# A change to a kernel

A Trainium2 kernel in raw Bass. Each change is traced through the code before it is run; then its result is given, and at the end why.

## The inputs

From the reference program:

~~~python
kernel_name = 'mk_decoder_preln_d2_seqx_r4_569f78'
~~~

The reference program's inputs, by name, type and shape:

~~~text
x: float32 [8, 256, 256]
ctx_2048: float32 [8, 256, 512]
mask_BxS2_fk1: float32 [8, 256]
mask_BxS2_if0: int32 [8, 256]
L0_attn_W_alpha_w: float32 [256, 256]
L0_attn_W_alpha_b: float32 [256]
L0_attn_W_B_w: float32 [256, 256]
L0_attn_W_B_b: float32 [256]
L0_attn_W_C_w: float32 [256, 256]
L0_attn_W_C_b: float32 [256]
L0_attn_D_param: float32 [256]
L0_attn_ln_w: float32 [256]
L0_attn_ln_b: float32 [256]
L0_xattn_W_src: float32 [512, 512]
L0_xattn_b_src: float32 [512]
L0_xattn_W_tgt: float32 [256, 256]
L0_xattn_b_tgt: float32 [256]
L0_xattn_W_out: float32 [256, 512]
L0_xattn_b_out: float32 [256]
L0_ffn_Wg: float32 [256, 8]
L0_ffn_W1: float32 [8, 256, 352]
L0_ffn_W2: float32 [8, 256, 352]
L0_ffn_W3: float32 [8, 352, 256]
L0_ffn_Ws1: float32 [256, 704]
L0_ffn_Ws2: float32 [256, 704]
L0_ffn_Ws3: float32 [704, 256]
L1_attn_W_query: float32 [16, 256, 16]
L1_attn_W_key: float32 [16, 256, 16]
L1_attn_W_val: float32 [16, 256, 16]
L1_attn_W_out: float32 [16, 16, 256]
L1_xattn_W_in: float32 [256, 256]
L1_xattn_b_in: float32 [256]
L1_xattn_g_res: float32 [256]
L1_xattn_g_init: float32 [512]
L1_ffn_clip_x: float32 [1]
L1_ffn_clip_down: float32 [1]
L1_ffn_w_gate: float32 [704, 256]
L1_ffn_w_up: float32 [704, 256]
L1_ffn_w_down: float32 [256, 704]
~~~

## The kernel

This version passes the check below. Parts that the changes do not touch are left out, as marked.

~~~python
from contextlib import ExitStack
import numpy as np
import concourse.bass as bass
from concourse import mybir
F32, F16, BF16, I32 = mybir.dt.float32, mybir.dt.float16, mybir.dt.bfloat16, mybir.dt.int32
ALU = mybir.AluOpType
ACT = mybir.ActivationFunctionType
AX = mybir.AxisListType.X
ds = bass.ds
P = 128
B, S, D, CD = 8, 256, 256, 512
T = B * S
NT = T // P
BLK = 512
NB = T // BLK
TB = BLK // P
KD, KC = D // P, CD // P
E, H = 8, 352
# ... lines 19 to 24 left out
WS = 64.0
# ... lines 26 to 34 left out
NEW = 2 * KD * H + NHC * D
# ... lines 36 to 40 left out
    off, _, m = SW[name]
# ... lines 42 to 44 left out
def wait(eng, sem, count):
    if not (isinstance(count, int) and count <= 0):
        eng.wait_ge(sem, count)
# ... lines 48 to 52 left out
def prepare(nc, k, a):
    with ExitStack() as ctx:
# ... lines 55 to 57 left out
        high = ctx.enter_context(nc.semaphore("w_high"))
        low = ctx.enter_context(nc.semaphore("w_low"))
        made = ctx.enter_context(nc.semaphore("const_made"))
        block = ctx.enter_context(nc.Block())
# ... lines 62 to 64 left out
        def _(sp):
            for lo, hi, piece_in in zip(cuts, cuts[1:], w_in):
                sp.dma_start(stage[:, lo:hi], a["sw"][:, lo:hi]).then_inc(piece_in, 16)
            sp.dma_start(k.X[:], a["x"].rearrange("(n p) d -> p n d", p=P)).then_inc(x_in, 16)
            sp.dma_start(k.vec[:], a["vec"]).then_inc(x_in, 16)
            for r in range(6):
                sp.dma_start(k.rows[:, r, :], a["rows"][r:r + 1, :].to_broadcast([P, D])).then_inc(x_in, 16)
            sp.wait_ge(x_in, 16 * 8)
        @block.scalar
        def _(act):
            for i, (lo, hi) in enumerate(zip(cuts, cuts[1:])):
                act.wait_ge(w_in[i], 16)
                nc.scalar.activation(k.sw[0][:, lo:hi], stage[:, lo:hi], ACT.Copy, scale=WS).then_inc(high, 1)
        @block.vector
        def _(dve):
            nc.vector.memset(k.ones[:], 1.0)
            nc.vector.memset(k.ones16[:], 1.0)
            for i, (lo, hi) in enumerate(zip(cuts, cuts[1:])):
                dve.wait_ge(high, i + 1)
                nc.vector.scalar_tensor_tensor(k.sw[1][:, lo:hi], stage[:, lo:hi], WS, k.sw[0][:, lo:hi],
                                               ALU.mult, ALU.subtract).then_inc(low, 1)
        @block.gpsimd
        def _(pool):
            nc.gpsimd.memset(k.ident[:], 0.0).then_inc(made, 1)
            nc.gpsimd.memset(k.half[:], -0.5).then_inc(made, 1)
            pool.wait_ge(made, 1)
            nc.gpsimd.affine_select(out=k.ident[:], in_=k.ident[:], compare_op=ALU.not_equal, fill=1.0,
                                    base=0, pattern=[[-1, P]], channel_multiplier=1).then_inc(made, 1)
            pool.wait_ge(made, 3)
            nc.gpsimd.tensor_copy(k.identb[:], k.ident[:]).then_inc(made, 1)
def layer_stats(nc, k, tag, ctx, second):
    sem = lambda n: ctx.enter_context(nc.semaphore(f"{tag}_{n}"))
# ... lines 97 to 103 left out
    def pool_part(pool):
        step = [0]
# ... lines 106 to 121 left out
def normalise(nc, k, tag, second=False, w=None, b=None):
    with ExitStack() as ctx:
        sem = lambda n: ctx.enter_context(nc.semaphore(f"{tag}_{n}"))
        xn = ctx.enter_context(nc.sbuf_tensor(f"{tag}_xn", [P, NT, D], F32))
        full = ctx.enter_context(nc.sbuf_tensor(f"{tag}_full", [P, 2, KD, BLK], F32))
        dve_stats, pool_stats = layer_stats(nc, k, tag, ctx, second)
        s_xn, s_turned, s_full, s_high, s_low = sem("xn"), sem("turned"), sem("full"), sem("high"), sem("low")
        block = ctx.enter_context(nc.Block())
# ... lines 130 to 141 left out
        def _(pool):
            pool_stats(pool)
# ... lines 144 to 155 left out
        def _(act):
            for i in range(NB):
                if i >= 2:
                    act.wait_ge(s_low, i - 1)
                for c in range(KD):
                    act.wait_ge(s_turned, KD * i + c + 1)
                    nc.scalar.activation(full[:, i % 2, c, :], k.ps[:, 2 * (i % 2) + c, :], ACT.Identity,
                                         scale=1.0 if w is None else k.vec[:, w + c:w + c + 1],
# ... lines 164 to 166 left out
def ssm(nc, k):
    with ExitStack() as ctx:
        sb = lambda n, s, d=F32: ctx.enter_context(nc.sbuf_tensor("ssm_" + n, s, d))
        sem = lambda n: ctx.enter_context(nc.semaphore("ssm_" + n))
# ... lines 171 to 173 left out
        s_au, s_evac, s_scan, s_high, s_low = sem("au"), sem("evac"), sem("scan"), sem("high"), sem("low")
        s_y, s_n1, s_x, s_res = sem("y"), sem("n1"), sem("x"), sem("res")
        block = ctx.enter_context(nc.Block())
# ... lines 177 to 211 left out
        def _(act):
            with act.Fori(0, NB) as i:
                for m, (_, bias, fn, dst) in enumerate(AU):
                    for c in range(KD):
                        act.wait_ge(s_au, 4 * i + 2 * m + c + 1)
                        nc.scalar.activation(dst[:, c, ds(i * BLK, BLK)], k.ps[:, 2 * m + c, :], fn,
                                             scale=1.0 / WS, bias=k.vec[:, bias + c:bias + c + 1]).then_inc(s_evac, 1)
        @block.gpsimd
        def _(pool):
            with pool.Fori(0, NB) as i:
                cols = ds(i * BLK, BLK)
                pool.wait_ge(s_scan, 4 * i + 4)
                nc.gpsimd.tensor_copy(h_split[0][:, :, cols], h[:, :, cols]).then_inc(s_high, 1)
                pool.wait_ge(s_high, i + 1)
                nc.gpsimd.tensor_tensor(h_split[1][:, :, cols], h[:, :, cols], h_split[0][:, :, cols],
                                        ALU.subtract).then_inc(s_low, 1)
        @block.vector
        def _(dve):
            def scans(i):
                dve.wait_ge(s_evac, 4 * i + 4)
                for c in range(KD):
                    for b in range(BLK // S):
                        cols = ds(i * BLK + b * S, S)
                        nc.vector.tensor_tensor_scan(h[:, c, cols], alpha[:, c, cols], u[:, c, cols], 0.0,
                                                     ALU.mult, ALU.add).then_inc(s_scan, 1)
            def residual(i):
                for j in range(TB):
                    t = ds(i * TB + j, 1)
                    n = i * TB + j
                    nc.vector.tensor_scalar(res[:, 0, :], k.X[:, t, :], k.mv[:, t, 0], k.r1[:, t],
                                            ALU.subtract, ALU.mult).then_inc(s_res, 1)
# ... lines 243 to 245 left out
                    nc.vector.tensor_tensor(res[:, 0, :], res[:, 1, :], k.X[:, ds(n, 1), :], ALU.add).then_inc(s_res, 1)
                    dve.wait_ge(s_res, 4 * n + 3)
                    nc.vector.tensor_tensor(res[:, 1, :], res[:, 0, :], k.rows[:, R_BC, :], ALU.add).then_inc(s_res, 1)
                    dve.wait_ge(s_res, 4 * n + 4)
                    dve.wait_ge(s_y, n + 1)
                    nc.vector.scalar_tensor_tensor(k.X[:, ds(n, 1), :], k.ps[:, 4 + j, 0:D], 1.0 / WS, res[:, 1, :],
                                                   ALU.mult, ALU.add).then_inc(s_x, 1)
                    dve.wait_ge(s_x, n + 1)
            scans(0)
            with dve.Fori(1, NB) as i:
                scans(i)
                residual(i - 1)
            residual(NB - 1)
def three_pass(nc, out, stationary, moving, first=True, last=True):
    for n, (ps, pm) in enumerate(PASSES):
# ... lines 261 to 267 stand in the diff
        ctx_in = sb("ctx_in", [P, 2, KC, BLK])
        ctx_h, ctx_l = sb("ctx_h", [P, 2, KC, BLK], F16), sb("ctx_l", [P, 2, KC, BLK], F16)
        mask_row = sb("mask_row", [P, T])
        biased = sb("biased", [P, 2, BLK])
        masked = sb("masked", [P, 2, BLK])
        qk_h, qk_l = sb("qk_h", [P, 4, BLK], F16), sb("qk_l", [P, 4, BLK], F16)
        vtmp = sb("vtmp", [P, 2, D])
        negm = sb("negm", [B, S])
        negh = sb("negh", [B, S], F16)
        s_ctx = [sem("ctx0"), sem("ctx1")]
# ... lines 278 to 284 stand in the diff
        def _(sp):
            sp.dma_start(negm[:], a["mask"]).then_inc(s_mask, 16)
            sp.dma_start(k.mask_col[:], a["maskT"]).then_inc(s_mask, 16)
            sp.dma_start(mask_row[:], a["mask"].rearrange("(o b) s -> o (b s)", o=1).to_broadcast([P, T])).then_inc(s_mask, 16)
            for i in range(2):
                sp.dma_start(ctx_in[:, i], a["ctxT"][:, :, i * BLK:(i + 1) * BLK]).then_inc(s_ctx[i], 16)
            for i in range(2, NB):
                sp.wait_ge(s_cl, i - 1)
                sp.dma_start(ctx_in[:, i % 2], a["ctxT"][:, :, i * BLK:(i + 1) * BLK]).then_inc(s_ctx[i % 2], 16)
            sp.wait_ge(s_neg, 2)
            sp.dma_start(k.negmask, negh[:]).then_inc(s_negout, 16)
            sp.wait_ge(s_negout, 16)
        @block.tensor
        def _(pe):
            def two_blocks(ii):
                for s in range(2):
                    i = 2 * ii + s
                    for m, (name, c, _) in enumerate(UNITS):
                        if m == 2:
                            pe.wait_ge(s_cl, i + 1)
                        wait(pe, s_biased, 4 * i + m - 1)
                        for kc in range(KD if name == "tgt" else KC):
                            src = (lambda p: k.nT[p][:, kc, ds(i * BLK, BLK)]) if name == "tgt" else \
                                  (lambda p: (ctx_h, ctx_l)[p][:, s, kc, :])
                            mm = three_pass(nc, k.ps[:, m % 2, :], lambda p: weight(k, name, kc, p)[:, c * P:(c + 1) * P],
                                            src, kc == 0, kc == (KD if name == "tgt" else KC) - 1)
# ... lines 311 to 324 left out
        def _(act):
# ... lines 326 to 346 left out
            for m in range(4):
                act.wait_ge(s_out[m], 32 * NB)
        @block.vector
        def _(dve):
            dve.wait_ge(s_mask, 48)
            nc.vector.tensor_scalar(negm[:], negm[:], 0.0, NEG, ALU.is_equal, ALU.mult).then_inc(s_neg, 1)
            dve.wait_ge(s_neg, 1)
            nc.vector.tensor_copy(negh[:], negm[:]).then_inc(s_neg, 1)
            for i in range(NB):
                for m in range(4):
                    n = 4 * i + m
                    dve.wait_ge(s_biased, n + 1)
                    if n >= 2:
                        dve.wait_ge(s_low, n - 1)
                    nc.vector.tensor_tensor(masked[:, n % 2, :], biased[:, n % 2, :], mask_row[:, i * BLK:(i + 1) * BLK],
                                            ALU.mult).then_inc(s_masked, 1)
                for j in range(TB):
                    n = TB * i + j
                    dve.wait_ge(s_v, n + 1)
                    if n >= 2:
                        dve.wait_ge(s_vm, n - 1)
                    nc.vector.scalar_tensor_tensor(vtmp[:, n % 2, :], k.ps[:, 2 + j % 2, 0:D], 1.0 / WS, k.rows[:, R_BV, :],
                                                   ALU.mult, ALU.add).then_inc(s_vt, 1)
                    dve.wait_ge(s_xb, n + 1)
                    dve.wait_ge(s_o, n + 1)
                    nc.vector.scalar_tensor_tensor(k.X[:, n, :], k.ps[:, 4 + j % 2, 0:D], 1.0 / WS, k.X[:, n, :],
# ... lines 373 to 378 stand in the diff
                for j in range(TB):
                    n = TB * i + j
                    nc.gpsimd.tensor_tensor(k.X[:, n, :], k.X[:, n, :], k.rows[:, R_BO, :], ALU.add).then_inc(s_xb, 1)
                for m in range(4):
                    n = 4 * i + m
                    pool.wait_ge(s_high, n + 1)
                    nc.gpsimd.tensor_tensor(qk_l[:, m, :], masked[:, n % 2, :], qk_h[:, m, :], ALU.subtract).then_inc(s_low, 1)
                for j in range(TB):
# ... lines 387 to 614 stand in the diff
        def _(pe):
            def one_block(i):
                for m, (name, c) in enumerate((("q", 0), ("q", 1), ("k", 0), ("k", 1))):
                    wait(pe, s_low, 4 * i)
                    for kc in range(KD):
                        mm = three_pass(nc, k.ps[:, m, :], lambda p: weight(k, name, kc, p)[:, c * P:(c + 1) * P],
                                        lambda p: k.nT[p][:, kc, ds(i * BLK, BLK)], kc == 0, kc == KD - 1)
                    mm.then_inc(s_qk, 1)
                for j in range(TB):
                    wait(pe, s_vout, TB * i)
                    for kc in range(KD):
                        mm = three_pass(nc, k.ps[:, 4 + j, 0:D], lambda p: k.nT[p][:, kc, ds(i * BLK + j * P, P)],
                                        lambda p: weight(k, "v", kc, p), kc == 0, kc == KD - 1)
                    mm.then_inc(s_v, 1)
            peeled(pe, NB, one_block)
        @block.scalar
        def _(act):
            def one_block(i):
                for m in range(4):
                    act.wait_ge(s_qk, 4 * i + m + 1)
                    wait(act, s_out[m], 32 * i)
                    nc.scalar.activation(qk_h[:, m, :], k.ps[:, m, :], ACT.Copy, scale=1.0 / WS).then_inc(s_high, 1)
                for j in range(TB):
                    act.wait_ge(s_v, TB * i + j + 1)
                    nc.scalar.activation(k.V[:, ds(i * TB + j, 1), :], k.ps[:, 4 + j, 0:D], ACT.Copy,
                                         scale=1.0 / WS).then_inc(s_vout, 1)
            peeled(act, NB, one_block)
        @block.vector
        def _(dve):
            with dve.Fori(0, NB) as i:
                for m in range(4):
# ... lines 646 to 651 stand in the diff
                for m in range(4):
                    sp.wait_ge(s_low, 4 * i + m + 1)
                    for p, part in enumerate((qk_h, qk_l)):
                        sp.dma_start(k.mqk[m // 2, p, (m % 2) * P:(m % 2 + 1) * P, ds(i * BLK, BLK)],
                                     part[:, m, :]).then_inc(s_out[m], 16)
            for m in range(4):
                sp.wait_ge(s_out[m], 32 * NB)
def route(nc, k):
    with ExitStack() as ctx:
        sb = lambda n, s, d=F32: ctx.enter_context(nc.sbuf_tensor("rt_" + n, s, d))
        sem = lambda n: ctx.enter_context(nc.semaphore("rt_" + n))
        L, m1, d, ex = sb("L", [P, NT, E]), sb("m1", [P, NT]), sb("d", [P, NT, E]), sb("ex", [P, NT, E])
        gt, eq, rank = sb("gt", [P, NT, E, E]), sb("eq", [P, NT, E, E]), sb("rank", [P, NT, E])
        before = sb("before", [P, E, E])
        s_l, s_step, s_ex, s_before = sem("logits"), sem("step"), sem("ex"), sem("before")
        block = ctx.enter_context(nc.Block())
        @block.gpsimd
        def _(pool):
            nc.gpsimd.memset(before[:], 1.0).then_inc(s_before, 1)
            pool.wait_ge(s_before, 1)
            nc.gpsimd.affine_select(out=before[:], in_=before[:], compare_op=ALU.is_gt, fill=0.0, base=0,
                                    pattern=[[1, E], [-1, E]], channel_multiplier=0).then_inc(s_before, 1)
        @block.tensor
        def _(pe):
            for t in range(NT):
                for kc in range(KD):
                    mm = three_pass(nc, k.ps[:, 0, t * E:(t + 1) * E], lambda p: k.nT[p][:, kc, t * P:(t + 1) * P],
                                    lambda p: weight(k, "g", kc, p), kc == 0, kc == KD - 1)
            mm.then_inc(s_l, 1)
        @block.scalar
        def _(act):
            act.wait_ge(s_step, 3)
            nc.scalar.activation(ex[:], d[:], ACT.Exp).then_inc(s_ex, 1)
        @block.vector
        def _(dve):
            step = [0]
# ... lines 688 to 713 left out
def expert_ffn(nc, k, a):
    NS = NB * EA
    with ExitStack() as ctx:
        sb = lambda n, s, d=F32: ctx.enter_context(nc.sbuf_tensor("ex_" + n, s, d))
        sem = lambda n: ctx.enter_context(nc.semaphore("ex_" + n))
# ... lines 719 to 722 left out
        s_gu, s_gate, s_hid, s_high, s_low, s_y, s_x = (sem(n) for n in ("gu", "gate", "hid", "high", "low", "y", "x"))
        s_win, s_wh, s_wl = [sem("win0"), sem("win1")], sem("wh"), sem("wl")
        block = ctx.enter_context(nc.Block())
        @block.sync
        def _(sp):
            def load(e, s):
                sp.dma_start(stage[:, s, :], a["mw"][:, ds(e * NEW, NEW)]).then_inc(s_win[s], 16)
            load(0, 0)
            load(1, 1)
            with sp.Fori(1, EA // 2) as i:
                for s in range(2):
                    sp.wait_ge(s_wl, 2 * i + s - 1)
                    load(2 * i + s, s)
        @block.tensor
        def _(pe):
            def gate_up(n, s):
                e, cols = n // NB, (n % NB) * BLK
                slot = (e % 2) * NEW
                if not isinstance(n, int):
                    e, cols, slot = pe.snap(e), pe.snap(cols), pe.snap(slot)
# ... lines 743 to 751 left out
            def down(n, s):
                slot = ((n // NB) % 2) * NEW
                if not isinstance(n, int):
                    slot = pe.snap(slot)
# ... lines 756 to 801 left out
        def _(pool):
            with pool.Fori(0, NS // 2) as i:
                for s in range(2):
                    for c, (_, w) in enumerate(HCH):
                        pool.wait_ge(s_high, 2 * NHC * i + NHC * s + c + 1)
                        nc.gpsimd.tensor_tensor(hl[0:w, s, c, :], hid[0:w, (s + c) % 2, :], hh[0:w, s, c, :],
                                                ALU.subtract).then_inc(s_low, 1)
        @block.vector
        def _(dve):
# ... lines 811 to 814 left out
            def hidden(n, s):
                for c, (_, w) in enumerate(HCH):
                    q = (s + c) % 2
                    wait(dve, s_low, NHC * n + c - 1)
                    dve.wait_ge(s_gate, NHC * n + c + 1)
                    nc.vector.tensor_tensor(hid[0:w, q, :], k.ps[0:w, 2 * q + 1, :], gate[0:w, q, :], ALU.mult).then_inc(s_hid, 1)
            def add(n, e, b):
                for j in range(TB):
                    t = b * TB + j
                    dve.wait_ge(s_y, TB * n + j + 1)
                    nc.vector.scalar_tensor_tensor(k.X[:, t, :], k.ps[:, 4 + j, 0:D], k.wexp[:, t, ds(e, 1)],
                                                   k.X[:, t, :], ALU.mult, ALU.add).then_inc(s_x, 1)
            def expert(e, s, last=False):
                for b in range(NB):
                    n = NB * e + b
                    if not (last and b == NB - 1):
                        hidden(n + 1, (b + 1) % 2)
                    add(n, e, b)
                    if b == 1 and not last:
                        split(e + 1, 1 - s)
            split(0, 0)
            hidden(0, 0)
            expert(0, 0)
            with dve.Fori(0, EA // 2 - 1) as i:
                expert(2 * i + 1, 1)
                expert(2 * i + 2, 0)
# ... lines 841 to 856 stand in the diff
        sb = lambda n, s, d=F32: ctx.enter_context(nc.sbuf_tensor("dp_" + n, s, d))
        sem = lambda n: ctx.enter_context(nc.semaphore("dp_" + n))
        patch_i, patch = sb("patch_i", [B, S], I32), sb("patch", [B, S])
        ends, neg = sb("ends", [B, S]), sb("neg", [B, S])
        ones, iota = sb("ones", [P, S]), sb("iota", [P, S])
        endT, qcol = sb("endT", [P, KD, B]), sb("qcol", [P, KD])
        hit = sb("hit", [P, 2, 2, S], BF16)
        mark, plug = sb("mark", [P, S]), sb("plug", [P, S])
        dist, M = sb("dist", [P, 2, S]), sb("M", [P, 2, 2, S])
        cx, junk = sb("cx", [P, NT, CD]), sb("junk", [P, CD])
        ss, u = sb("ss", [P, NT]), sb("u", [P, NT, D])
        s_patch, s_cx, s_step, s_turn, s_ss, s_rs = (sem(n) for n in ("patch", "cx", "step", "turn", "ss", "rs"))
        s_hit, s_cnt, s_arg, s_M, s_u, s_y, s_x, s_bin, s_mark = (sem(n) for n in ("hit", "cnt", "arg", "M", "u", "y", "x", "bin", "mark"))
        block = ctx.enter_context(nc.Block())
        @block.sync
        def _(sp):
            sp.dma_start(patch_i[:], a["patch"]).then_inc(s_patch, 16)
            sp.dma_start(cx[:], a["ctx"].rearrange("(n p) d -> p n d", p=P)).then_inc(s_cx, 16)
# ... lines 875 to 887 left out
        def _(pool):
            step = [0]
# ... lines 890 to 900 left out
        def _(dve):
            step = [0]
# ... lines 903 to 979 left out
def add(nc, k, dve, b, s_y, s_x, s_bin):
# ... lines 981 to 987 left out
def quant_ffn(nc, k, a, out):
    NQ = len(QCH)
    RMAX = bass.bass_isa.ReduceOp.max
    with ExitStack() as outer:
# ... lines 992 to 1001 left out
        with ExitStack() as ctx:
            sb = lambda n, s, d=F32: ctx.enter_context(nc.sbuf_tensor("q1_" + n, s, d))
            sem = lambda n: ctx.enter_context(nc.semaphore("q1_" + n))
# ... lines 1005 to 1030 left out
            def _(pool):
                pool_stats(pool)
                pool.wait_ge(s_pmax, 1)
                nc.gpsimd.partition_all_reduce(gmax[:, 0:1], pmax[:], P, RMAX).then_inc(s_gmax, 1)
            @block.scalar
            def _(act):
                act.wait_ge(s_w, 64)
                nc.scalar.activation(clip[:], clip[:], ACT.Sigmoid).then_inc(s_sig, 1)
                for n, (_, w_in, w_out, dst) in enumerate(TURNS):
                    act.wait_ge(s_tw, n + 1)
                    nc.scalar.activation(dst, k.ps[0:w_out if n >= 4 * NQ else P, n % 4, 0:P if n >= 4 * NQ else w_in],
                                         ACT.Copy).then_inc(s_evac, 1)
# ... lines 1043 to 1104 left out
        with ExitStack() as ctx:
            sem = lambda n: ctx.enter_context(nc.semaphore("q2_" + n))
            gate = ctx.enter_context(nc.sbuf_tensor("q2_gate", [P, 2, BLK], F32))
# ... lines 1108 to 1122 left out
            def _(act):
                def one_block(i):
                    for c, (lo, w) in enumerate(QCH):
                        act.wait_ge(s_gu, NQ * i + c + 1)
                        wait(act, s_h, NQ * i + c - 1)
                        nc.scalar.activation(gate[0:w, c % 2, :], k.ps[0:w, 2 * (c % 2), :], ACT.Silu,
                                             scale=wsc[0:w, c:c + 1]).then_inc(s_gate, 1)
                peeled(act, NB, one_block)
# ... lines 1131 to 1142 left out
        with ExitStack() as ctx:
            sem = lambda n: ctx.enter_context(nc.semaphore("q3_" + n))
            pmax = ctx.enter_context(nc.sbuf_tensor("q3_pmax", [P, 1], F32))
            hq = ctx.enter_context(nc.sbuf_tensor("q3_hq", [P, NQ, T], BF16))
# ... lines 1147 to 1151 left out
            def _(pool):
                pool.wait_ge(s_pmax, 1)
                nc.gpsimd.partition_all_reduce(gmax[:, 1:2], pmax[:], P, RMAX).then_inc(s_gmax, 1)
# ... lines 1155 to 1180 left out
            def _(act):
                for i in range(NB):
                    for c, (lo, w) in enumerate(QCH):
                        act.wait_ge(s_clip, NQ * i + c + 1)
                        nc.scalar.activation(hq[0:w, c, i * BLK:(i + 1) * BLK], hF[0:w, c, i * BLK:(i + 1) * BLK], ACT.Copy,
                                             bias=-MAGIC).then_inc(s_hq, 1)
# ... lines 1187 to 1197 left out
            def _(sp):
                o = out.rearrange("(n p) d -> p n d", p=P)
                for i in range(NB):
                    sp.wait_ge(s_res, TB * (i + 1))
                    sp.dma_start(o[:, i * TB:(i + 1) * TB, :], y[:, i * TB:(i + 1) * TB, :]).then_inc(s_out, 16)
                sp.wait_ge(s_out, 16 * NB)
def build(nc, a, out, stop=None):
    with ExitStack() as ctx:
        def sb(name, shape, dt=F32):
            return ctx.enter_context(nc.sbuf_tensor(name, shape, dt))
        k = Shared()
        k.X = sb("X", [P, NT, D])
        k.nT = [sb("nT_high", [P, KD, T], F16), sb("nT_low", [P, KD, T], F16)]
        k.sw = [sb("sw_high", [P, NSW], F16), sb("sw_low", [P, NSW], F16)]
        k.ident, k.identb = sb("ident", [P, P]), sb("identb", [P, P], BF16)
        k.half, k.ones = sb("half", [P, NT]), sb("ones", [P, 32])
        k.ones16 = sb("ones16", [P, P], BF16)
        k.st, k.mv = sb("st", [P, NT, 6]), sb("mv", [P, NT, 2])
        k.r1, k.fac = sb("r1", [P, NT]), sb("fac", [P, NT])
        k.V = sb("V", [P, NT, D])
        k.mask_col, k.wexp = sb("mask_col", [P, NT]), sb("wexp", [P, NT, EA])
        dram = lambda n, s, d: nc.dram_tensor(n, s, d, kind="Internal").ap()
        k.xqk, k.mqk = dram("xqk", (2, 2, D, T), F16), dram("mqk", (2, 2, D, T), F16)
        k.negmask = dram("negmask", (B, S), F16)
# ... lines 1222 to 1224 left out
        k.ps = ctx.enter_context(nc.psum_tensor("ps", [P, 8, 512], F32))
# ... lines 1226 to 1228 left out
                def _(pool):
                    pool.sem_clear(range(first, 256))
        with nc.semaphore("first") as f:
# ... lines 1232 to 1243 left out
        for name, stage in stages:
            stage()
            if name == stop and name != "ffn":
                with nc.semaphore("dbg") as s, nc.Block() as block:
                    @block.sync
                    def _(sp):
                        sp.dma_start(out.rearrange("(n p) d -> p n d", p=P), k.X[:]).then_inc(s, 16)
                        sp.wait_ge(s, 16)
# ... lines 1252 to 1258 left out
    heads = lambda w: w.transpose(1, 0, 2).reshape(D, D)
    mo = np.zeros((16, 32, D), f)
# ... lines 1261 to 1303 left out
~~~

## The check

Each version is built for the chip and then run in the instruction-level simulator with its race detector on. The run must end, and the outputs must be finite and agree with the reference within bounds. A version can fail by a data race, a semaphore race, a deadlock, NaN or inf, wrong values, a read of memory that it has not written, or a refusal by the build. The simulator fills memory that was never written with NaN and refuses most reads of bytes that still belong to an earlier tile. The race detector takes semaphore waits and drains, with what follows from them, as order. Queue order serves between TensorE's matmuls and transposes, except in the row-tile case below; on another engine it does not order a compute instruction's write after an earlier compute instruction's read, whatever the distance. It also counts as data races, when nothing orders them, two engines on one PSUM bank and 32-partition quadrant, reads included; two matmuls from different row tiles of one tiling mode into one bank and quadrant; and two Pool instructions in which different Q7 cores both read or both write the same 16 partitions, the cores being counted from each operand's start partition. A wait on an engine's compute instruction covers its earlier compute instructions. Most reads of SBUF or PSUM bytes last written under another tensor's name are refused, padding included.

## Change 1, to the kernel above

~~~diff
--- before.py
+++ after.py
@@ -261,7 +261,7 @@
         mm = nc.tensor.matmul(out, stationary(ps), moving(pm), start=first and n == 0,
                               stop=last and n == len(PASSES) - 1)
     return mm
-def cross_project(nc, k, a):
+def cross_project(nc, k, a, A):
     with ExitStack() as ctx:
         sb = lambda n, s, d=F32: ctx.enter_context(nc.sbuf_tensor("xp_" + n, s, d))
         sem = lambda n: ctx.enter_context(nc.semaphore("xp_" + n))
@@ -278,7 +278,7 @@
         s_mask, s_ch, s_cl, s_qk, s_biased, s_masked = sem("mask"), sem("ch"), sem("cl"), sem("qk"), sem("biased"), sem("masked")
         s_high, s_low, s_v, s_vt, s_vm, s_o, s_x = (sem(n) for n in ("high", "low", "v", "vt", "vm", "o", "x"))
         s_out = [sem(f"out{m}") for m in range(4)]
-        s_neg, s_negout, s_xb = sem("neg"), sem("negout"), sem("xb")
+        s_neg, s_negout, s_xb, s_fill = sem("neg"), sem("negout"), sem("xb"), sem("fill")
         block = ctx.enter_context(nc.Block())
         UNITS = (("tgt", 0, V_BTGT), ("tgt", 1, V_BTGT + 1), ("src", 0, V_BSRC), ("src", 1, V_BSRC + 1))
         @block.sync
@@ -373,6 +373,7 @@
                                                    ALU.mult, ALU.add).then_inc(s_x, 1)
         @block.gpsimd
         def _(pool):
+            A.fill(nc, pool, s_fill)
             for i in range(NB):
                 pool.wait_ge(s_ch, i + 1)
                 nc.gpsimd.tensor_tensor(ctx_l[:, i % 2], ctx_in[:, i % 2], ctx_h[:, i % 2], ALU.subtract).then_inc(s_cl, 1)
@@ -387,228 +388,297 @@
                     n = TB * i + j
                     pool.wait_ge(s_vt, n + 1)
                     nc.gpsimd.tensor_scalar(k.V[:, n, :], vtmp[:, n % 2, :], k.mask_col[:, n:n + 1], None, ALU.mult).then_inc(s_vm, 1)
-def attention(nc, k, tag, heads, dim, qk, wname, wk0, negmask):
-    MROW = 96
-    G = heads // 4
-    UN = 2 * G
-    MU = heads
-    beside = {4: (3, 3, 2, 0), 8: (3, 3, 3, 3, 2, 2, 0, 0)}[UN]
-    nsm = sum(1 for x in beside if x)
+class Heads:
+    def __init__(self, nc, k, ctx, tag, heads, dim, masked):
+        sb = lambda n, s, d=F32: ctx.enter_context(nc.sbuf_tensor(tag + n, s, d))
+        self.tag, self.heads, self.dim, self.masked = tag, heads, dim, masked
+        self.top = 96 if masked else 64
+        self.shift = self.top + 1
+        self.groups = heads // 4
+        self.units = 2 * self.groups
+        self.wide = S if dim < 32 else 2 * S
+        self.Q, self.K = sb("Q", [P, NSLOT * heads, S], F16), sb("K", [P, NSLOT * heads, S], F16)
+        self.V = sb("Vb", [P, 2, 2, heads * 32])
+    def fill(self, nc, pool, filled):
+        heads = self.heads * NSLOT
+        if self.masked:
+            nc.gpsimd.memset(self.Q[96:P, 0:heads, :], 1.0).then_inc(filled, 1)
+            nc.gpsimd.memset(self.K[96:P, 0:heads, :], 1.0).then_inc(filled, 1)
+        else:
+            nc.gpsimd.memset(self.Q[:], 0.0).then_inc(filled, 1)
+            nc.gpsimd.memset(self.K[0:64, :, :], 0.0).then_inc(filled, 1)
+            nc.gpsimd.memset(self.K[64:P, :, :], 1.0).then_inc(filled, 1)
+        if self.dim < 32:
+            nc.gpsimd.memset(self.V[:], 1.0).then_inc(filled, 1)
+        pool.wait_ge(filled, 2 if self.masked else 4)
+NSLOT = 4
+def has(b, before=0, after=0):
+    return not isinstance(b, int) or (b >= before and b + after < B)
+def over_batches(eng, step):
+    step(0, 0)
+    step(1, 1)
+    with eng.Fori(1, B // 2 - 1) as i:
+        step(2 * i, 0)
+        step(2 * i + 1, 1)
+    step(B - 2, 0)
+    step(B - 1, 1)
+def attention(nc, k, A, qk, wname, wk0, negmask):
+    tag, heads, dim, top, shift = A.tag, A.heads, A.dim, A.top, A.shift
+    Q, K, V, G, UN = A.Q, A.K, A.V, A.groups, A.units
+    MU = 2 * UN
+    HALF, AT_REC, AT_DIV = UN // 2, 3 * UN // 8, 3 * UN // 4
+    NC = G * S
     scale = float(dim) ** -0.5
     loads = 7 if negmask is not None else 6
+    den_row, den_col = (0, S) if dim == 32 else (dim, 0)
     with ExitStack() as ctx:
         sb = lambda n, s, d=F32: ctx.enter_context(nc.sbuf_tensor(tag + n, s, d))
         sem = lambda n: ctx.enter_context(nc.semaphore(tag + n))
-        NSLOT = 3
-        Q, K = sb("Q", [P, NSLOT * heads, S], F16), sb("K", [P, NSLOT * heads, S], F16)
-        V = sb("Vb", [P, 2, 2, heads * 32])
         pT = sb("pT", [P, 2, 4 * S])
         nmx = sb("nmx", [P, 2, 2, heads])
         nmT = sb("nmT", [heads, 2, S], F16)
-        rec, o = sb("rec", [P, S]), sb("o", [P, 2, S])
-        oh, ol = sb("oh", [P, 2, G, S], F16), sb("ol", [P, 2, G, S], F16)
-        s_load = [sem(f"load{i}") for i in range(NSLOT)]
-        s_init, s_v, s_mx, s_red, s_turn, s_nmT = (sem(n) for n in ("init", "v", "mx", "red", "turn", "nmT"))
-        s_nmin = [sem("nmin0"), sem("nmin1")]
-        s_st, s_exp, s_pv, s_rec, s_o, s_oh, s_ol, s_out, s_x = (sem(n) for n in ("st", "exp", "pv", "rec", "o", "oh", "ol", "out", "x"))
+        sums = sb("sums", [P, 2, G, A.wide])
+        den, rec = sb("den", [P, heads * S // P]), sb("rec", [P, heads * S // P])
+        den_d, rec_d = (nc.dram_tensor(tag + n, (4, NC), F32, kind="Internal").ap() for n in ("den_d", "rec_d"))
+        recb = sb("recb", [P, NC])
+        o = sb("o", [P, NC])
+        oh, ol = sb("oh", [P, NC], F16), sb("ol", [P, NC], F16)
+        s_load, s_nmin = [sem("load0"), sem("load1")], [sem("nmin0"), sem("nmin1")]
+        s_v, s_mx, s_red, s_turn, s_nmT = (sem(n) for n in ("v", "mx", "red", "turn", "nmT"))
+        s_st, s_exp, s_pv, s_sum, s_rec, s_o, s_oh, s_ol, s_out, s_x = (sem(n) for n in ("st", "exp", "pv", "sum", "rec", "o", "oh", "ol", "out", "x"))
+        s_denw, s_denr, s_recw, s_recr = (sem(n) for n in ("denw", "denr", "recw", "recr"))
         block = ctx.enter_context(nc.Block())
-        def slot(b):
-            return (b % NSLOT) * heads
         @block.sync
         def _(sp):
-            def load(b, sl):
-                cols = ds(b * S, S)
+            def load(b, s):
+                sl = (b % NSLOT) * heads
+                cols = b * S
+                if not isinstance(b, int):
+                    sl, cols = sp.snap(sl), sp.snap(cols)
+                wait(sp, s_pv, UN * (b - NSLOT + 1))
                 for dst, src, parts in ((Q, 0, (0, 1, 0)), (K, 1, (0, 0, 1))):
                     for r, part in enumerate(parts):
-                        sp.dma_start(dst[r * dim:(r + 1) * dim, sl * heads:(sl + 1) * heads, :],
-                                     qk[src, part].rearrange("(h d) t -> d h t", d=dim)[:, :, cols]).then_inc(s_load[sl], 16)
+                        sp.dma_start(dst[r * dim:(r + 1) * dim, ds(sl, heads), :],
+                                     qk[src, part].rearrange("(h d) t -> d h t", d=dim)[:, :, ds(cols, S)]).then_inc(s_load[s], 16)
                 if negmask is not None:
-                    sp.dma_start(K[MROW:MROW + 1, sl * heads:(sl + 1) * heads, :],
-                                 negmask[ds(b, 1), :].rearrange("o (h s) -> o h s", h=1).to_broadcast([1, heads, S])).then_inc(s_load[sl], 16)
-            def maxima(b):
+                    sp.dma_start(K[top:top + 1, ds(sl, heads), :],
+                                 negmask[ds(b, 1), :].rearrange("o (h s) -> o h s", h=1).to_broadcast([1, heads, S])).then_inc(s_load[s], 16)
+            def maxima(b, s):
+                sl = (b % NSLOT) * heads
+                if not isinstance(b, int):
+                    sl = sp.snap(sl)
                 sp.wait_ge(s_nmT, b + 1)
-                sp.dma_start(Q[MROW + 1:MROW + 2, slot(b):slot(b) + heads, :], nmT[:, b % 2, :]).then_inc(s_nmin[b % 2], 16)
-            sp.wait_ge(s_init, 4 if negmask is None else 5)
+                sp.dma_start(Q[shift:shift + 1, ds(sl, heads), :], nmT[:, s, :]).then_inc(s_nmin[s], 16)
+            def gather(b, s):
+                sp.wait_ge(s_sum, G * b + G)
+                for j in range(4):
+                    sp.dma_start(den_d[j:j + 1, :], sums[32 * j + den_row:32 * j + den_row + 1, s, :, den_col:den_col + S]).then_inc(s_denw, 16)
+                sp.wait_ge(s_denw, 64 * b + 64)
+                sp.dma_start(den[:], den_d.rearrange("j (a e) -> (j a) e", a=32)).then_inc(s_denr, 16)
+            def scatter(b):
+                sp.wait_ge(s_rec, b + 1)
+                wait(sp, s_o, b)
+                sp.dma_start(rec_d.rearrange("j (a e) -> (j a) e", a=32), rec[:]).then_inc(s_recw, 16)
+                sp.wait_ge(s_recw, 16 * b + 16)
+                for j in range(4):
+                    sp.dma_start(recb[32 * j:32 * j + 32, :], rec_d[j:j + 1, :].to_broadcast([32, NC])).then_inc(s_recr, 16)
+            def step(b, s):
+                if has(b, before=1):
+                    gather(b - 1, 1 - s)
+                if has(b, after=2):
+                    load(b + 2, s)
+                if has(b, before=1):
+                    scatter(b - 1)
+                if has(b, after=1):
+                    maxima(b + 1, 1 - s)
             load(0, 0)
             load(1, 1)
-            maxima(0)
-            for b in range(1, B):
-                if b + 1 < B:
-                    if b >= 2:
-                        sp.wait_ge(s_pv, UN * (b - 1))
-                    load(b + 1, (b + 1) % NSLOT)
-                maxima(b)
-            for i in range(2):
-                sp.wait_ge(s_nmin[i], 16 * (B // 2))
+            maxima(0, 0)
+            over_batches(sp, step)
+            gather(B - 1, 1)
+            scatter(B - 1)
         @block.gpsimd
         def _(pool):
-            nc.gpsimd.memset(Q[:], 0.0).then_inc(s_init, 1)
-            nc.gpsimd.memset(K[:], 0.0).then_inc(s_init, 1)
-            nc.gpsimd.memset(V[:], 0.0).then_inc(s_init, 1)
-            pool.wait_ge(s_init, 3)
-            nc.gpsimd.memset(K[MROW:P, :, :], 1.0).then_inc(s_init, 1)
-            pool.wait_ge(s_init, 4)
-            if negmask is not None:
-                nc.gpsimd.memset(Q[MROW:P, :, :], 1.0).then_inc(s_init, 1)
-                pool.wait_ge(s_init, 5)
-            def values(b):
-                if b >= 2:
-                    pool.wait_ge(s_pv, UN * (b - 1))
-                nc.gpsimd.tensor_copy(V[:, b % 2].rearrange("p c (h d) -> p c h d", d=32)[:, :, :, 0:dim],
-                                      k.V[:, 2 * b:2 * b + 2, :].rearrange("p c (h d) -> p c h d", d=dim)).then_inc(s_v, 1)
-            values(0)
-            for b in range(B):
-                if b + 1 < B:
-                    values(b + 1)
-                for g in range(G):
-                    n = G * b + g
-                    pool.wait_ge(s_oh, n + 1)
-                    nc.gpsimd.tensor_tensor(ol[:, b % 2, g, :], o[:, n % 2, :], oh[:, b % 2, g, :], ALU.subtract).then_inc(s_ol, 1)
+            def values(b, s):
+                wait(pool, s_pv, UN * (b - 1))
+                nc.gpsimd.tensor_copy(V[:, s].rearrange("p c (h d) -> p c h d", d=32)[:, :, :, 0:dim],
+                                      k.V[:, ds(2 * b, 2), :].rearrange("p c (h d) -> p c h d", d=dim)).then_inc(s_v, 1)
+            def low(b):
+                pool.wait_ge(s_oh, b + 1)
+                nc.gpsimd.tensor_tensor(ol[:], o[:], oh[:], ALU.subtract).then_inc(s_ol, 1)
+            def step(b, s):
+                if has(b, after=1):
+                    values(b + 1, 1 - s)
+                if has(b, before=1):
+                    low(b - 1)
+            values(0, 0)
+            over_batches(pool, step)
+            low(B - 1)
         @block.tensor
         def _(pe):
             def max_unit(b, m):
-                n = MU * b + m
                 tc, hp = m // (heads // 2), m % (heads // 2)
-                if n >= 2:
-                    pe.wait_ge(s_red, n - 1)
+                sl = (b % NSLOT) * heads + 2 * hp
+                if not isinstance(b, int):
+                    sl = pe.snap(sl)
+                wait(pe, s_red, MU * b + m - 1)
                 for e in range(2):
-                    h = slot(b) + 2 * hp + e
-                    mm = nc.tensor.matmul(k.ps[:, n % 2, e * S:(e + 1) * S], Q[0:MROW + 1, h, tc * P:(tc + 1) * P],
-                                          K[0:MROW + 1, h, :], start=True, stop=True)
+                    mm = nc.tensor.matmul(k.ps[:, m % 2, e * S:(e + 1) * S], Q[0:top + 1, ds(sl + e, 1), tc * P:(tc + 1) * P],
+                                          K[0:top + 1, ds(sl + e, 1), :], start=True, stop=True)
                 mm.then_inc(s_mx, 1)
-            def turn(b):
-                pe.wait_ge(s_red, MU * (b + 1))
-                if b >= 1:
-                    pe.wait_ge(s_x, b - 1)
+            def turn(b, s):
+                pe.wait_ge(s_red, MU * b + MU)
+                wait(pe, s_x, b - 2)
                 for tc in range(2):
-                    mm = nc.tensor.transpose(k.ps[0:heads, 7, tc * P:(tc + 1) * P], nmx[:, b % 2, tc, :], k.ident[:])
+                    mm = nc.tensor.transpose(k.ps[0:heads, 7, tc * P:(tc + 1) * P], nmx[:, s, tc, :], k.ident[:])
                 mm.then_inc(s_turn, 1)
             def scores(b, u):
-                n = UN * b + u
                 g, c = u // 2, u % 2
-                if n >= 2:
-                    pe.wait_ge(s_exp, n - 1)
+                sl = (b % NSLOT) * heads + 4 * g
+                if not isinstance(b, int):
+                    sl = pe.snap(sl)
+                wait(pe, s_exp, UN * b + u - 1)
                 for j in range(4):
-                    h = slot(b) + 4 * g + j
-                    mm = nc.tensor.matmul(k.ps[:, 2 + 2 * (n % 2) + j // 2, (j % 2) * S:(j % 2 + 1) * S],
-                                          K[0:MROW + 2, h, c * P:(c + 1) * P], Q[0:MROW + 2, h, :], start=True, stop=True)
+                    mm = nc.tensor.matmul(k.ps[:, 2 + 2 * (u % 2) + j // 2, (j % 2) * S:(j % 2 + 1) * S],
+                                          K[0:shift + 1, ds(sl + j, 1), c * P:(c + 1) * P], Q[0:shift + 1, ds(sl + j, 1), :], start=True, stop=True)
                 mm.then_inc(s_st, 1)
-            def weigh(b, u):
-                n = UN * b + u
+            def weigh(b, s, u):
                 g, c = u // 2, u % 2
-                pe.wait_ge(s_exp, n + 1)
-                if c == 0 and G * b + g >= 1:
-                    pe.wait_ge(s_o, G * b + g)
-                for what in range(2):
+                at = (g % 2) * S if A.wide == S else 0
+                pe.wait_ge(s_exp, UN * b + u + 1)
+                if c == 0:
+                    wait(pe, s_sum, G * b + g - (1 if A.wide == S else 0))
+                for what in range(A.wide // S):
                     for j in range(4):
                         h = 4 * g + j
-                        lhs = V[:, b % 2, c, 32 * h:32 * h + 32] if what == 0 else k.ones[:, :]
-                        mm = nc.tensor.matmul(k.ps[32 * j:32 * j + 32, 6, what * S:(what + 1) * S], lhs,
-                                              pT[:, n % 2, j * S:(j + 1) * S], start=c == 0 and what == 0, stop=c == 1,
+                        lhs = V[:, s, c, 32 * h:32 * h + 32] if what == 0 else k.ones[:, :]
+                        mm = nc.tensor.matmul(k.ps[32 * j:32 * j + 32, 6, at + what * S:at + (what + 1) * S], lhs,
+                                              pT[:, u % 2, j * S:(j + 1) * S], start=c == 0 and what == 0, stop=c == 1,
                                               skip_group_check=True)
                 mm.then_inc(s_pv, 1)
             def output(b):
-                pe.wait_ge(s_ol, G * (b + 1))
-                if b + 1 < B:
-                    pe.wait_ge(s_nmT, b + 2)
+                pe.wait_ge(s_ol, b + 1)
+                pe.wait_ge(s_nmT, min(b + 3, B) if isinstance(b, int) else b + 3)
                 for tc in range(2):
                     for g in range(G):
                         mm = three_pass(nc, k.ps[:, 7, tc * D:(tc + 1) * D],
-                                        lambda p: (oh, ol)[p][:, b % 2, g, tc * P:(tc + 1) * P],
+                                        lambda p: (oh, ol)[p][:, g * S + tc * P:g * S + (tc + 1) * P],
                                         lambda p: weight(k, wname, wk0 + g, p), g == 0, g == G - 1)
                 mm.then_inc(s_out, 1)
+            def step(b, s):
+                pe.wait_ge(s_nmin[s], 8 * b + 16 - 8 * s)
+                pe.wait_ge(s_v, b + 1)
+                scores(b, 0)
+                for u in range(UN):
+                    if u + 1 < UN:
+                        scores(b, u + 1)
+                    if u < HALF and has(b, after=1):
+                        for e in range(2):
+                            max_unit(b + 1, UN + 2 * u + e)
+                    if u == HALF and has(b, after=1):
+                        turn(b + 1, 1 - s)
+                    if u == HALF and has(b, after=2):
+                        pe.wait_ge(s_load[s], loads * (8 * b + 32 - 8 * s))
+                    if u >= HALF and has(b, after=2):
+                        for e in range(2):
+                            max_unit(b + 2, 2 * (u - HALF) + e)
+                    weigh(b, s, u)
+                    if u == 0 and has(b, before=2):
+                        output(b - 2)
             pe.wait_ge(s_load[0], 16 * loads)
             for m in range(MU):
                 max_unit(0, m)
-            turn(0)
-            for b in range(B):
-                if b + 1 < B:
-                    pe.wait_ge(s_load[(b + 1) % NSLOT], 16 * loads * ((b + 1) // NSLOT + 1))
-                pe.wait_ge(s_nmin[b % 2], 16 * (b // 2 + 1))
-                pe.wait_ge(s_v, b + 1)
-                scores(b, 0)
-                m = 0
-                for u in range(UN):
-                    if u + 1 < UN:
-                        scores(b, u + 1)
-                    if b + 1 < B:
-                        for _ in range(beside[u]):
-                            max_unit(b + 1, m)
-                            m += 1
-                        if u == nsm:
-                            turn(b + 1)
-                    weigh(b, u)
-                    if u == 0 and b >= 1:
-                        output(b - 1)
+            turn(0, 0)
+            pe.wait_ge(s_load[1], 16 * loads)
+            for m in range(UN):
+                max_unit(1, m)
+            over_batches(pe, step)
+            output(B - 2)
             output(B - 1)
         @block.scalar
         def _(act):
-            def turned(b):
+            def turned(b, s):
                 act.wait_ge(s_turn, b + 1)
-                if b >= 2:
-                    act.wait_ge(s_nmin[b % 2], 16 * (b // 2))
-                nc.scalar.activation(nmT[:, b % 2, :], k.ps[0:heads, 7, 0:S], ACT.Copy).then_inc(s_nmT, 1)
-            turned(0)
-            for b in range(B):
+                if has(b, before=2):
+                    act.wait_ge(s_nmin[s], 8 * b - 8 * s)
+                nc.scalar.activation(nmT[:, s, :], k.ps[0:heads, 7, 0:S], ACT.Copy).then_inc(s_nmT, 1)
+            def high(b):
+                act.wait_ge(s_o, b + 1)
+                wait(act, s_out, b)
+                nc.scalar.activation(oh[:], o[:], ACT.Copy).then_inc(s_oh, 1)
+            def step(b, s):
                 for u in range(UN):
-                    n = UN * b + u
-                    if n >= 2:
-                        act.wait_ge(s_pv, n - 1)
-                    act.wait_ge(s_st, n + 1)
-                    nc.scalar.activation(pT[:, n % 2, :].rearrange("p (b c) -> p b c", b=2),
-                                         k.ps[:, 2 + 2 * (n % 2):4 + 2 * (n % 2), :], ACT.Exp, scale=scale).then_inc(s_exp, 1)
-                    if b + 1 < B and u == nsm:
-                        turned(b + 1)
-                    if u >= 2 and u % 2 == 0:
-                        heads_high(nc, act, o, oh, s_o, s_oh, s_ol, G, b, u // 2 - 1)
-                heads_high(nc, act, o, oh, s_o, s_oh, s_ol, G, b, G - 1)
+                    wait(act, s_pv, UN * b + u - 1)
+                    act.wait_ge(s_st, UN * b + u + 1)
+                    nc.scalar.activation(pT[:, u % 2, :].rearrange("p (b c) -> p b c", b=2),
+                                         k.ps[:, 2 + 2 * (u % 2):4 + 2 * (u % 2), :], ACT.Exp, scale=scale).then_inc(s_exp, 1)
+                    if u == HALF and has(b, after=1):
+                        turned(b + 1, 1 - s)
+                if has(b, before=1):
+                    high(b - 1)
+            turned(0, 0)
+            over_batches(act, step)
+            high(B - 1)
         @block.vector
         def _(dve):
-            def reduce(b, m):
-                n = MU * b + m
+            def reduce(b, s, m):
                 tc, hp = m // (heads // 2), m % (heads // 2)
-                dve.wait_ge(s_mx, n + 1)
-                if m == 0 and b >= 2:
+                dve.wait_ge(s_mx, MU * b + m + 1)
+                if m == 0 and has(b, before=2):
                     dve.wait_ge(s_turn, b - 1)
-                nc.vector.tensor_reduce(nmx[:, b % 2, tc, 2 * hp:2 * hp + 2],
-                                        k.ps[:, n % 2, :].rearrange("p (e s) -> p e s", e=2), AX, ALU.max,
+                nc.vector.tensor_reduce(nmx[:, s, tc, 2 * hp:2 * hp + 2],
+                                        k.ps[:, m % 2, :].rearrange("p (e s) -> p e s", e=2), AX, ALU.max,
                                         negate=True).then_inc(s_red, 1)
-            def divide(b, g):
-                n = G * b + g
+            def collect(b, s, g):
+                at = (g % 2) * S if A.wide == S else 0
+                if g == 0:
+                    wait(dve, s_o, b - 1)
                 dve.wait_ge(s_pv, UN * b + 2 * g + 2)
-                nc.vector.reciprocal(rec[:], k.ps[:, 6, S:2 * S]).then_inc(s_rec, 1)
-                dve.wait_ge(s_rec, n + 1)
-                if n >= 2:
-                    dve.wait_ge(s_ol, n - 1)
-                nc.vector.tensor_tensor(o[:, n % 2, :], k.ps[:, 6, 0:S], rec[:], ALU.mult).then_inc(s_o, 1)
+                nc.vector.tensor_copy(sums[:, s, g, :], k.ps[:, 6, at:at + A.wide]).then_inc(s_sum, 1)
+            def invert(b):
+                dve.wait_ge(s_denr, 16 * b + 16)
+                wait(dve, s_recw, 16 * b)
+                nc.vector.reciprocal(rec[:], den[:]).then_inc(s_rec, 1)
+            def divide(b, s):
+                dve.wait_ge(s_recr, 64 * b + 64)
+                wait(dve, s_ol, b)
+                nc.vector.tensor_tensor(o[:].rearrange("p (g s) -> p g s", g=G), sums[:, s, :, 0:S],
+                                        recb[:].rearrange("p (g s) -> p g s", g=G), ALU.mult).then_inc(s_o, 1)
             def residual(b):
                 dve.wait_ge(s_out, b + 1)
-                nc.vector.scalar_tensor_tensor(k.X[:, 2 * b:2 * b + 2, :], k.ps[:, 7, :].rearrange("p (c d) -> p c d", c=2),
-                                               1.0 / WS, k.X[:, 2 * b:2 * b + 2, :], ALU.mult, ALU.add).then_inc(s_x, 1)
+                nc.vector.scalar_tensor_tensor(k.X[:, ds(2 * b, 2), :], k.ps[:, 7, :].rearrange("p (c d) -> p c d", c=2),
+                                               1.0 / WS, k.X[:, ds(2 * b, 2), :], ALU.mult, ALU.add).then_inc(s_x, 1)
+            def step(b, s):
+                for u in range(UN):
+                    if u < HALF and has(b, after=1):
+                        for e in range(2):
+                            reduce(b + 1, 1 - s, UN + 2 * u + e)
+                    if u >= HALF and has(b, after=2):
+                        for e in range(2):
+                            reduce(b + 2, s, 2 * (u - HALF) + e)
+                    if u == 1 and has(b, before=2):
+                        residual(b - 2)
+                    if u % 2 == 1:
+                        collect(b, s, u // 2)
+                    if u == AT_REC and has(b, before=1):
+                        invert(b - 1)
+                    if u == AT_DIV and has(b, before=1):
+                        divide(b - 1, 1 - s)
             for m in range(MU):
-                reduce(0, m)
-            for b in range(B):
-                m = 0
-                for u in range(UN):
-                    if b + 1 < B:
-                        for _ in range(beside[u]):
-                            reduce(b + 1, m)
-                            m += 1
-                    if u % 2 == 1:
-                        divide(b, u // 2)
-                    if u == 1 and b >= 1:
-                        residual(b - 1)
+                reduce(0, 0, m)
+            for m in range(UN):
+                reduce(1, 1, m)
+            over_batches(dve, step)
+            invert(B - 1)
+            residual(B - 2)
+            divide(B - 1, 1)
             residual(B - 1)
-def heads_high(nc, act, o, oh, s_o, s_oh, s_ol, G, b, g):
-    n = G * b + g
-    act.wait_ge(s_o, n + 1)
-    nc.scalar.activation(oh[:, b % 2, g, :], o[:, n % 2, :], ACT.Copy).then_inc(s_oh, 1)
-def self_project(nc, k):
+def self_project(nc, k, A):
     with ExitStack() as ctx:
         sem = lambda n: ctx.enter_context(nc.semaphore("mp_" + n))
         qk_h = ctx.enter_context(nc.sbuf_tensor("mp_qk_h", [P, 4, BLK], F16))
         qk_l = ctx.enter_context(nc.sbuf_tensor("mp_qk_l", [P, 4, BLK], F16))
-        s_qk, s_high, s_low, s_v, s_vout = sem("qk"), sem("high"), sem("low"), sem("v"), sem("vout")
+        s_qk, s_high, s_low, s_v, s_vout, s_fill = sem("qk"), sem("high"), sem("low"), sem("v"), sem("vout"), sem("fill")
         s_out = [sem(f"out{m}") for m in range(4)]
         block = ctx.enter_context(nc.Block())
         @block.tensor
@@ -646,6 +716,9 @@
                     dve.wait_ge(s_high, 4 * i + m + 1)
                     nc.vector.scalar_tensor_tensor(qk_l[:, m, :], k.ps[:, m, :], 1.0 / WS, qk_h[:, m, :],
                                                    ALU.mult, ALU.subtract).then_inc(s_low, 1)
+        @block.gpsimd
+        def _(pool):
+            A.fill(nc, pool, s_fill)
         @block.sync
         def _(sp):
             with sp.Fori(0, NB) as i:
@@ -841,16 +914,20 @@
             expert(EA - 1, 1, last=True)
 def cross_attention(nc, k, a):
     normalise(nc, k, "n1")
-    cross_project(nc, k, a)
-    attention(nc, k, "xa", 8, 32, k.xqk, "o", KD, k.negmask)
+    with ExitStack() as ctx:
+        A = Heads(nc, k, ctx, "xa", 8, 32, True)
+        cross_project(nc, k, a, A)
+        attention(nc, k, A, k.xqk, "o", KD, k.negmask)
 def experts(nc, k, a):
     normalise(nc, k, "n2")
     route(nc, k)
     expert_ffn(nc, k, a)
 def self_attention(nc, k, a):
     normalise(nc, k, "n3")
-    self_project(nc, k)
-    attention(nc, k, "ma", 16, 16, k.mqk, "mo", 0, None)
+    with ExitStack() as ctx:
+        A = Heads(nc, k, ctx, "ma", 16, 16, False)
+        self_project(nc, k, A)
+        attention(nc, k, A, k.mqk, "mo", 0, None)
 def depool(nc, k, a):
     normalise(nc, k, "n4", second=True, w=V_GRES)
     with ExitStack() as ctx:
~~~

### Trace

1. Hunks in order.
- `cross_project` and `self_project` take `A`, gain `s_fill`, and call `A.fill` on Pool.
- New class `Heads` owns `Q`, `K` ([P, 4·heads, S] F16) and `V`, and `fill` replaces the `s_init` memsets. xa: heads 8, dim 32, top 96, shift 97, G 2, UN 4, MU 8, wide 512. ma: heads 16, dim 16, top 64, shift 65, G 4, UN 8, MU 16, wide 256.
- `attention` has NSLOT 4 and loads alternate on `s_load[0/1]`. `over_batches` runs b = 0, 1 in Python, 2..5 in a `Fori`, and 6, 7 in Python.
- New buffers are `sums`, `den`, `recb`, DRAM `den_d`, `rec_d`, and single `o`, `oh`, `ol`; `rec` is reshaped. New semaphores are `s_sum`, `s_denw`, `s_denr`, `s_recw`, `s_recr`.
- PSUM: maxima in banks 0/1, scores in 2..5, weigh in 6, turn and output in 7.
- The callers open an `ExitStack` around projection and attention.

2. Does `fill` cover what is read?
- xa: loads write rows 0..95, the mask writes K row 96, and maxima write Q row 97. The fill sets rows 96..127 to 1. Matmuls read rows 0..97, all written. V is written whole by `values`, since dim is 32.
- ma: rows 48..63 are zero. Q row 64 is 0 against K 1, and Q row 65 is −max against K 1. V columns 16..31 of each head are 1, so PSUM row 32j+16 holds the denominator (`den_row` = 16).
- The waits of 2 and 4 equal the memset counts.
- The memsets within one fill are back to back with no wait. xa writes Q[96:] and K[96:] from the same start partition. ma writes `K[0:64]` and `K[64:P]`, disjoint partitions, and `Q[:]` and `V[:]` start at 0.
- With cores counted from the operand's start partition, `K[64:P]` has cores 0..3 writing partitions 64..127. The memset just before on `Q[:]` and the one just after on `V[:]` have cores 4..7 writing those partitions.
- The check counts two Pool instructions in which different Q7 cores both write the same 16 partitions as a data race. The old code put `pool.wait_ge(s_init, 3)` before `memset(K[MROW:P])` and `wait_ge(s_init, 4)` after it. There the first wait also guarded overlapping bytes, while the second in ma separated it from `values(0)`. The new ma fill has no wait on either side of `K[64:P]`. This is a candidate race.

3. The same question for xa. `fill` ends with `wait_ge(filled, 2)` before the first `tensor_tensor` on `ctx_l`, and both memsets start at 96, so the cores match and xa is ordered. That closing wait is needed for nothing else in `cross_project`, and it matches the partition-wise reading of the rule.

4. Space. ma per partition: Q and K 64·256·2 = 32 KiB each, V 8 KiB, pT 8, sums 2·4·256·4 = 8, recb 4, o 4, oh and ol 4, about 101 KiB. The old total was about 48+8+8+3+8 = 75 KiB. xa holds 16+16+4 = 36 KiB during `cross_project`, whose printed buffers are 16+16+8+8+8+2+1.5 ≈ 60 KiB. `NSW` is left out, so the total cannot be formed. X, nT and V take 48 KiB of about 208.

5. Load semaphores. `load(b+2, s)` in step b increments `s_load[s]`. PE waits for `loads*(8b+32−8s)`: b=0 gives 32·loads (batches 0 and 2), b=1 gives 32·loads (1 and 3), and b=5 gives 64·loads (1, 3, 5, 7).
- Can load(2) overlap load(0) on `s_load[0]`? `maxima(0,0)` first waits `s_nmT ≥ 1`, which follows PE's wait on load 0, so it cannot.
- load(3) in step 1 follows `maxima(1)` (`s_nmT ≥ 2`), after PE waited on `s_load[1]`. load(4) follows gather(1), after PE's step 0 wait.
- Slot reuse: load(4) waits `s_pv ≥ UN`, the end of batch 0.

6. `s_nmin`. `8b+16−8s` gives 16, 16, 32 and 64 for b = 0, 1, 2, 7. ACT's `8b−8s` for b=2 gives 16, which is maxima(0) done before `nmT[:,0]` is rewritten. maxima(2) follows turned(2), which PE issues after its step-1 and step-0 waits.

7. Max units. PE issues batch 0 fully, the first half of 1, then per step the second half of b+1 and the first half of b+2. The running index is MU·b+m, and DVE follows the same order. reduce(b+2, m=0) waits `s_turn ≥ b+1`, so turn(b) has read `nmx[:, s]`. MU is even, so `m % 2` alternates banks under `s_red ≥ n−1`.

8. Bank 7. The order is turn(b+1) at HALF of step b, then output(b−1) at u=0 of step b+1.
- output(b) waits `s_nmT ≥ b+3`, the copy of turn(b+2). In the `Fori` the outputs are 0..3, needing up to 6. output(5) needs min(8,8).
- turn(b+1) in step b must follow residual(b−2), which is `s_x ≥ b−1`, and the code has (b+1)−2. These agree.
- output(5) in step 7 follows turn(7) (`s_x ≥ 5`).
- The epilogue output(6) has no turn before it. It waits `s_ol ≥ 7`, behind divide(6) in DVE step 7 at AT_DIV, after residual(5) at u=1. output(7) follows divide(7), after residual(6). A wait on a DVE instruction covers its earlier ones.

9. Bank 6. xa: weigh with c=0 waits `s_sum ≥ G·b+g`, so the previous collect is complete.
- ma: `wide == S`, so the wait is `G·b+g−1`. For b=0, g=1, u=2, the wait is 0 and is skipped.
- weigh(0,0,2) writes `k.ps[32j:32j+32, 6, 256:512]` after only `s_exp ≥ 3`. collect(0,0,0) reads `k.ps[:, 6, 0:256]` after `s_pv ≥ 2`.
- Is PE ordered after that collect some other way? At u=2 PE's max units for batch 1 are m = 12, 13 and wait `s_red ≥ 16+12` at most, which is reduce m=11. DVE issues that at u=1 before `collect`. It does not cover the collect.
- exp 3 waits only `s_pv ≥ 1` and `s_st ≥ 3`.
- So a TensorE write and a VectorE read meet on bank 6 in all four quadrants. The Trainium skill page "PSUM — Partial Sum Buffer" states that disjoint columns of one bank and quadrant still collide. This is an unordered pair on every schedule of the ma attention.

10. The division chain.
- gather(b) waits `s_sum ≥ G·b+G`. The `den` rewrite follows scatter(b−1)'s `s_rec` wait on the same queue, and the `den_d` rewrite follows through the `s_denr` wait in invert.
- `rec_d` and `recb` are rewritten after `s_o ≥ b`, which follows `s_recr`. invert waits `s_recw ≥ 16b`.
- collect with g=0 waits `s_o ≥ b−1`. high waits `s_out ≥ b`, which also protects `ol`.
- Shapes: den is [128, 16] = 4·512 for xa and [128, 32] = 4·1024 for ma.
- Deadlock in xa? invert(b−1) at u=1 needs gather(b−1), whose sums are done. divide at u=3 needs scatter, behind load(b+2)'s wait on `s_pv ≥ UN(b−1)`, already met. high(b−1) ends ACT step b, and output(b−1) sits in PE step b+1. No cycle appears.

11. Build. `ds(sl + e, 1)` on the stationary operand uses a register offset after `pe.snap`. `expert_ffn` snaps a weight slot too, but its uses are left out, so legality cannot be settled here. The Trainium skill does not say whether the builder accepts it.

12. Weighing. The xa stage shows no fault in the printed lines. In the ma stage the fill's `K[64:P]` memset may be flagged first as a Pool race. The bank 6 conflict between weigh for g=1 and collect for g=0 is certain under the check's rule. Both are data races. A refusal for space or register operands would come earlier but is not shown. The forecast is a data race.

Verdict before the run: it fails with a data race (chance of passing: 4 in 100).

### Result

The version failed with a data race.

~~~text
RaceCondition: Serialization hazard (Pool instruction with Q7 core 4 writing SBUF partitions 64-79 then Pool instruction with Q7 core 0 writing SBUF partitions 64-79): the earlier instruction is Pool instruction #227 and engine Pool is only synchronized with Pool instructions through #226 when the current instruction issues; two Q7 cores both reading, or both writing, the same 16 SBUF partitions at the same time can corrupt data and hang the Pool engine (seen on trn2 hardware). Make the Pool engine wait for the earlier instruction's completion before it issues the current one.
Earlier instruction:
I-6588 :  PL Memset out=[dt.float16@maQ_set:[[16384, 128], [1, 16384]]] mode=Const constant=0  update:S[mp_fill]++1
Current instruction:
I-6590 :  PL Memset out=[dt.float16@maK_set+1048576:[[16384, 64], [1, 16384]]] mode=Const constant=15360  update:S[mp_fill]++1
~~~

## Trying a fix

Step 2 found this: #227, I-6588, is the ma memset of `Q[:]`, core 4 on partitions 64-79; I-6590 is `K[64:P]`, core 0. Waits must stand before `K[64:P]` and before `V[:]`. Step 9's bank 6 pair is mended too, through weigh's `s_sum` count.

~~~diff
--- before.py
+++ after.py
@@ -408,5 +408,7 @@
             nc.gpsimd.memset(self.Q[:], 0.0).then_inc(filled, 1)
             nc.gpsimd.memset(self.K[0:64, :, :], 0.0).then_inc(filled, 1)
+            pool.wait_ge(filled, 2)
             nc.gpsimd.memset(self.K[64:P, :, :], 1.0).then_inc(filled, 1)
+            pool.wait_ge(filled, 3)
         if self.dim < 32:
             nc.gpsimd.memset(self.V[:], 1.0).then_inc(filled, 1)
@@ -548,5 +550,5 @@
                 pe.wait_ge(s_exp, UN * b + u + 1)
                 if c == 0:
-                    wait(pe, s_sum, G * b + g - (1 if A.wide == S else 0))
+                    wait(pe, s_sum, G * b + g)
                 for what in range(A.wide // S):
                     for j in range(4):
~~~

The waits for 2 and 3 separate the shifted-core memset from its neighbours on both sides; the counts match the memsets issued. Weigh for each group now follows the previous collect, so bank 6 has one user. That collect needs only pairs already issued by PE, so no cycle appears in the ma order. The ma attention has not yet been shown to run, and left-out lines or an ordering missed there remain the risk. Chance of passing: 83 in 100.

The patched version passed the check.

The pass confirms the Pool waits; the patched version was not run on a chip. It cures the fault, though a count of 1 before `K[64:P]` would order `Q[:]`. No run tested the `s_sum` hunk alone; it gives up the ma overlap of weigh with the previous collect. The forecast's "needs only pairs already issued by PE" is false: `if g == 0:` adds `wait(dve, s_o, b - 1)`, and the collects for g = 2 and 3 stand on the vector queue behind `invert(b - 1)`, which waits for the DMA count `s_denr`. Its conclusion holds: the patched run ended without a deadlock.

## Why change 1 failed

The rule comes from the check: different Q7 cores both writing the same 16 partitions need a wait or an explicit drain, even on different tensors. Before the change, `pool.wait_ge(s_init, 3)` before `memset(K[MROW:P, :, :], 1.0)` gave that order. On trn2 such overlap can corrupt data and hang the Pool engine. The Trainium skill page "GPSIMD Engine Reference" agrees that consecutive Pool instructions are no barrier between cores.

The trace in hindsight. Step 2 decided it. It called the pair only a candidate, and step 12 called only the bank 6 conflict certain, although the check's rule makes the Pool hazard certain too and `self_project` runs before the ma attention.

One detail of step 2 is false: the memset just before `K[64:P]` is the one on `K[0:64]`, and `Q[:]` comes one earlier. The hazard it named is unaffected. Step 6 also says that PE issues `turned(2)`; ACT issues it, after the `turn(2)` that PE issues.

The step 9 conflict was not reached in the failing run. The patched version keeps `at` and orders the two accesses by waiting `s_sum ≥ G·b+g`. Steps 4 and 11 rested on left-out lines; the pass shows that the space and the register offsets built.

To carry over. When Pool memsets are regrouped and their waits merged into one at the end, compare the start partitions of all memsets between two waits. Two Pool instructions that both write, or both read, the same 16 partitions through different cores, as can happen when their operands start at different partitions, need a wait or an explicit drain between them, even on different tensors.
